# A change to a kernel

A Trainium2 kernel in raw Bass. Each change is traced through the code before it is run; then its result is given, and at the end why.

## The inputs

The reference program's inputs, by name, type and shape:

~~~text
x: float32 [8, 128, 256]
ctx_2048: float32 [8, 128, 256]
mask_Bx1x2048_fk1: float32 [8, 1, 256]
mask_BxS2_bk0: bool [8, 128]
L0_xattn_Wq: float32 [128, 128]
L0_xattn_bq: float32 [128]
L0_xattn_Wk: float32 [128, 128]
L0_xattn_bk: float32 [128]
L0_xattn_Wv: float32 [128, 128]
L0_xattn_bv: float32 [128]
L0_ffn_gate_w: float32 [256, 8]
L0_ffn_gate_b: float32 [8]
L0_ffn_w1: float32 [8, 256, 1024]
L0_ffn_b1: float32 [8, 1024]
L0_ffn_w2: float32 [8, 1024, 256]
L0_ffn_b2: float32 [8, 256]
L1_xattn_context_lens: int32 [1]
L1_xattn_Wq: float32 [256, 256]
L1_xattn_bq: float32 [256]
L1_xattn_gq: float32 [256]
L1_xattn_Wk: float32 [256, 256]
L1_xattn_bk: float32 [256]
L1_xattn_gk: float32 [256]
L1_xattn_Wv: float32 [256, 256]
L1_xattn_bv: float32 [256]
L1_xattn_Wk_img: float32 [256, 256]
L1_xattn_bk_img: float32 [256]
L1_xattn_gk_img: float32 [256]
L1_xattn_Wv_img: float32 [256, 256]
L1_xattn_bv_img: float32 [256]
L1_xattn_Wo: float32 [256, 256]
L1_xattn_bo: float32 [256]
L1_ffn_W1: float32 [1024, 256]
L1_ffn_b1: float32 [1024]
L1_ffn_W2: float32 [256, 1024]
L1_ffn_b2: float32 [256]
L1_ffn_s_act1: float32 [1]
L1_ffn_s_act2: float32 [1]
L2_xattn_Wq: float32 [256, 2048]
L2_xattn_Wk: float32 [256, 2048]
L2_xattn_Wv: float32 [256, 2048]
L2_xattn_Wo: float32 [2048, 256]
L2_ffn_W: float32 [256, 256]
L2_ffn_b: float32 [256]
L2_ffn_lora_A: float32 [8, 16, 256]
L2_ffn_lora_B: float32 [8, 256, 16]
L2_ffn_gate_w: float32 [8, 256]
L2_ffn_gate_b: float32 [8]
L3_ffn_attn_norm_w: float32 [256]
L3_ffn_q_w: float32 [2048, 256]
L3_ffn_k_w: float32 [512, 256]
L3_ffn_v_w: float32 [512, 256]
L3_ffn_o_w: float32 [256, 2048]
L3_ffn_q_norm_w: float32 [128]
L3_ffn_k_norm_w: float32 [128]
L3_ffn_ffn_norm_w: float32 [256]
L3_ffn_gate_w: float32 [8, 256]
L3_ffn_wg: float32 [8, 176, 256]
L3_ffn_wu: float32 [8, 176, 256]
L3_ffn_wd: float32 [8, 256, 176]
~~~

## The kernel

This version passes the check below. Parts that the changes do not touch are left out, as marked.

~~~python
from contextlib import ExitStack
import numpy as np
import concourse.bass as bass
from concourse import mybir
F32 = mybir.dt.float32
BF16 = mybir.dt.bfloat16
U8 = mybir.dt.uint8
U32 = mybir.dt.uint32
I32 = mybir.dt.int32
ALU = mybir.AluOpType
ACT = mybir.ActivationFunctionType
AX = mybir.AxisListType
B, T, D = 8, 128, 256
NT = B * T
# ... lines 15 to 26 left out
class Arena:
    def __init__(self, base):
        self.base, self.at = base, 0
    def view(self, shape, dtype=F32):
        n = int(np.prod(shape[1:]))
        words = {F32: n, BF16: (n + 1) // 2, U8: (n + 3) // 4}[dtype]
        assert self.at + words <= self.base.shape[1], (self.at + words, self.base.shape)
        flat = self.base[0:shape[0], self.at:self.at + words]
        self.at += words
        if dtype != F32:
            flat = flat.bitcast(dtype)
        if len(shape) == 2:
            return flat
        names = "abcdef"[:len(shape) - 1]
        return flat.rearrange(f"p ({' '.join(names)}) -> p {' '.join(names)}",
                              **dict(zip(names, shape[1:])))
def rows(ap, n=128):
    return ap.broadcast_to([n, ap.shape[-1]])
def build(nc, x, ctx, ctxT, mask, maskT, kvmask, a_wqT, a_wkT, a_wvT, a_bq, a_bk, a_bv, a_sel,
# ... lines 46 to 50 left out
    with ex:
# ... lines 52 to 55 left out
        P = ex.enter_context(nc.psum_tensor("P", [128, 8, 512], F32))
        X = sb("X", [128, B, D])
# ... lines 58 to 75 left out
        cst_p, cst_v = sem("cst_p"), sem("cst_v")
# ... lines 77 to 117 left out
        third.at = 8192
# ... lines 119 to 152 left out
        a_stk = [[sem(f"a_stk{p}{half}") for half in range(2)] for p in range(3)]
# ... lines 154 to 171 left out
        def s0_extra(eng, n, half):
            p, h0 = n % 3, 8 * half
            for e, S in enumerate((QS, KS)):
                eng.dma_start(S[p][72:90, h0:h0 + 8, :], SCRE[n, e].rearrange("r (a t) -> r a t", a=1)
                              .broadcast_to([18, 8, D])).then_inc(a_stk[p][half], 16)
        def s0_stack(sp, n, half):
# ... lines 178 to 181 left out
            done = a_stk[p][half]
# ... lines 183 to 207 left out
        def s0_pe(pe):
# ... lines 209 to 227 left out
            def scores(n, h):
                if h % 8 == 0:
                    pe.wait_ge(a_stk[n % 3][h // 8], 128 * (n // 3) + 128)
# ... lines 231 to 385 left out
        def s0_act(act):
            def queries_keys(n):
# ... lines 388 to 392 left out
                act.activation(qkb[:, 0, :], P[:, 5, 0:D], ACT.Identity, bias=bqs, scale=float(8.0 ** -0.5))
                act.activation(qkb[:, 1, :], P[:, 5, D:2 * D], ACT.Identity, bias=bqk[:, 1:2]).then_inc(a_qb, 1)
# ... lines 395 to 443 left out
        def s0_pool(pool):
# ... lines 445 to 488 left out
            for n in range(B + 3):
# ... lines 490 to 494 left out
                if n == 3:
                    pool.wait_ge(b_ld, 96)
                    pool.tensor_copy(upper, upperf).then_inc(cst_p, 1)
                    pool.memset(ones_b, 1.0).then_inc(cst_p, 1)
# ... lines 499 to 504 left out
        NB = 2 * NT // 128 + NE - 1
# ... lines 506 to 510 left out
        xg = [b2a.view([128, D]) for _ in range(4)]
# ... lines 512 to 523 left out
        combT = big3[0:NE, NT:2 * NT]
        b2w = sm.view([NE, D])
# ... lines 526 to 544 left out
        eb = b2a.view([1, NB]).bitcast(I32)
        XD = nc.dram_tensor("moe_x", (NT, D), F32, kind="Internal").ap()
        YD = nc.dram_tensor("moe_y", (2 * NT + 128 * NB, D), F32, kind="Internal").ap()
        (b_ld, b_lg, b_lgT, b_lt, b_LG, b_cT, b_cTs, b_up, b_h, b_dn, b_acc) = (
            sem("b_" + n) for n in "ld lg lgT lt LG cT cTs up h dn acc".split())
        b_w = [sem("b_w0"), sem("b_w1"), sem("b_w2")]
        b_rank, b_tr, b_pos, b_y, b_xt = a_mt, a_ot, a_m, a_o, a_x
        RANK0, TR0, POS0, Y0, XT0 = B, B, 3 * B, B, B
        b_sc = a_scr
        b_xg = [a_stk[0][0], a_stk[0][1], a_stk[1][0], a_stk[1][1]]
        b_ga = ((a_ld, 96), (a_msk, 32), (a_exd, 96), (a_mrow, 48 * B))
        b_xd, XD0 = a_stk[2][0], 256
        def gates(dve, c, on_exp, with_all, chosen=None):
            k = [14 * c]
            def step(ins):
                k[0] += 1
                ins.then_inc(g_step, 1)
                dve.wait_ge(g_step, k[0])
            def over_e(v):
                return v.rearrange("p (b a) -> p b a", a=1).broadcast_to([128, B, NE])
            step(dve.tensor_reduce(gm[:, 0], LG, AX.X, ALU.max))
            step(dve.tensor_tensor(ge, LG, over_e(gm[:, 0]), ALU.subtract))
            dve.wait_ge(g_exp, c + 1)
            v = (ge if on_exp else LG).rearrange("p b e -> p (b e)")
            mine = v.rearrange("p (b e a) -> p b e a", b=B, a=1).broadcast_to([128, B, NE, NE])
            other = (ge if on_exp else LG)
            o = other.rearrange("p b (a e) -> p b a e", a=1).broadcast_to([128, B, NE, NE])
            for g, op in ((0, ALU.is_gt), (1, ALU.is_equal)):
                t = dve.tensor_tensor(gt[g].rearrange("p (b e) f -> p b e f", b=B), o, mine, op)
            step(t)
            step(dve.tensor_tensor(gt[1].rearrange("p (b e) f -> p b (e f)", b=B),
                                   gt[1].rearrange("p (b e) f -> p b (e f)", b=B),
                                   low.rearrange("p (a n) -> p a n", a=1).broadcast_to([128, B, NE * NE]), ALU.mult))
            step(dve.tensor_tensor(gt[0], gt[0], gt[1], ALU.add))
            cf = comb.rearrange("p b e -> p (b e)")
            best = comb if chosen is None else chosen
            step(dve.tensor_reduce(cf, gt[0], AX.X, ALU.add))
            step(dve.tensor_scalar(best.rearrange("p b e -> p (b e)"), cf, 1.5, None, ALU.is_lt))
            step(dve.tensor_tensor(comb, best, ge, ALU.mult))
            step(dve.tensor_reduce(gm[:, 1], comb, AX.X, ALU.add))
            step(dve.tensor_reduce(gm[:, 2], ge, AX.X, ALU.add))
            step(dve.tensor_scalar(gm[:, 2], gm[:, 2], 1e-9 if with_all else 0.0, None, ALU.mult))
            step(dve.tensor_tensor(gm[:, 1], gm[:, 1], gm[:, 2], ALU.add))
            step(dve.reciprocal(gm[:, 3], gm[:, 1]))
            step(dve.tensor_tensor(comb, comb, over_e(gm[:, 3]), ALU.mult))
        def gates_act(act, c):
            act.wait_ge(g_step, 14 * c + 2)
            act.activation(ge, ge, ACT.Exp).then_inc(g_exp, 1)
        def logits_pe(pe, c, weights, loaded, pe_done, act_done, turned):
            pe.wait_ge(loaded[0], loaded[1])
            for t in range(2):
                pe.wait_ge(tb_ev, B * (c - 1) + 4 * t + 4)
                for k in range(KD):
                    m = pe.matmul(P[0:NE, 2 + t, :], weights[:, k, :], XNT[:, k, 512 * t:512 * t + 512],
                                  start=(k == 0), stop=(k == KD - 1))
                m.then_inc(pe_done, 1)
            for b in range(B):
                pe.wait_ge(act_done, b // 4 + 1)
                m = pe.transpose(P[:, 4, b * NE:b * NE + NE], lgT[:, b * T:b * T + T], idf[0:NE, 0:NE])
            m.then_inc(turned, 1)
        def logits_act(act, pe_done, act_done):
            for t in range(2):
                act.wait_ge(pe_done, t + 1)
                act.activation(lgT[:, 512 * t:512 * t + 512], P[0:NE, 2 + t, :], ACT.Copy).then_inc(act_done, 1)
        def s1_sp0(sp):
            for dst, src in ((gw, b_gate.rearrange("(k p) e -> p k e", p=128)), (gbb, rows(b_gateb)),
                             (low, rows(lower)), (upperf, b_upper), (b2w, b_b2),
                             (CT[:, :, 0:NT], ctxT.rearrange("(k p) n -> p k n", p=128))):
                sp.dma_start(dst, src).then_inc(b_ld, 16)
        def s1_rows(sp):
            sp.wait_ge(b_ld, 96)
            for b in range(B):
                sp.wait_ge(xn_ready, B + b + 1)
                sp.dma_start(XD[128 * b:128 * b + 128, :], XN[:, b, :]).then_inc(b_xd, 16)
                if b == B - 1:
                    sp.dma_start(part, b_part).then_inc(b_ld, 16)
                    sp.dma_start(steps, rows(b_steps)).then_inc(b_ld, 16)
        def s1_sp(sp):
            def weights1(j, e):
                sp.dma_start(w1x[j % 3], b_w1[bass.ds(e, 1)].rearrange("a p n -> p (a n)")).then_inc(b_w[j % 3], 16)
# ... lines 625 to 636 stand in the diff
                if j == 6:
                    sp.wait_ge(d_st, 2)
                    sp.dma_start(SCRM, d_am).then_inc(d_ld, 16)
                if j == 7:
                    sp.wait_ge(d_ld, 112)
                    sp.dma_start(d_all, rows(SCRM.rearrange("p a -> (p a)").rearrange("(o n) -> o n", o=1))).then_inc(d_ld, 16)
            sp.wait_ge(b_sc, 16 * NB)
            sp.wait_ge(b_dn, B + NB)
            for b in range(B):
                sp.dma_start(G2[:, b], YD[0:2 * NT, :].rearrange("(w b p) d -> b p w d", w=2, p=128)[b]).then_inc(
                    b_ga[b // 2][0], 16)
        def experts(eng, body):
            with eng.Fori(0, 3) as i:
                body(i, False)
            body(3, True)
        def ranks_pe(pe, done):
            seen = sel.rearrange("p b e -> p (b e)")
            pe.matmul(P[:, 7, 0:B * NE], upper, seen, start=True, stop=False)
            for b in range(B - 1):
                pe.matmul(P[:, 7, NE * b + NE:B * NE].rearrange("p (b e) -> p b e", e=NE), ones_b,
                          sel[:, b:b + 1, :].broadcast_to([128, B - 1 - b, NE]), start=False, stop=(b == B - 2))
            for b in range(B):
                m = pe.matmul(P[:, 6, 0:NE], ones_b, sel[:, b, :], start=(b == 0), stop=(b == B - 1))
            m.then_inc(done, 1)
        def slots_pe(pe, done):
            for i in range(2 * B):
# ... lines 663 to 668 stand in the diff
            pe.wait_ge(g_step, 7)
            pe.wait_ge(cst_p, 4)
            ranks_pe(pe, b_rank)
            pe.wait_ge(g_step, 14)
# ... lines 673 to 686 stand in the diff
                    pe.wait_ge(b_xt, XT0 + j - 1)
                for k in range(KD):
                    m = pe.transpose(P[:, 4 + j % 2, k * 128:k * 128 + 128], xg[j % 4][:, k * 128:k * 128 + 128], idf[:, :])
                m.then_inc(b_tr, 1)
            def up(j):
                pe.wait_ge(b_w[j % 3], 32 * (j // 3) + 32)
                pe.wait_ge(b_xt, XT0 + j + 1)
                if j >= 2:
                    pe.wait_ge(b_h, FC * (j - 1))
                for f in range(FC):
                    for k in range(KD):
                        m = pe.matmul(P[:, 2 * (j % 2) + f // 4, f % 4 * 128:f % 4 * 128 + 128],
                                      w1x[j % 3][:, k * F0 + f * 128:k * F0 + f * 128 + 128], xgT[j % 2][:, k, :],
                                      start=(k == 0), stop=(k == KD - 1))
                    m.then_inc(b_up, 1)
            def down(j):
                if j >= 2:
                    pe.wait_ge(b_y, Y0 + j - 1)
                for f in range(FC):
                    pe.wait_ge(b_h, FC * j + f + 1)
# ... lines 707 to 716 stand in the diff
                if j + 1 < NB:
                    up(j + 1)
                down(j)
        def s1_act(act):
            transposes_act(act, 1)
            logits_act(act, b_lg, b_lgT)
            gates_act(act, 0)
            act.wait_ge(b_cT, 1)
            for half in range(2):
                t = act.activation(combT[:, 512 * half:512 * half + 512], P[0:NE, 5 - half, :], ACT.Copy)
            t.then_inc(b_cTs, 1)
            for j in range(NB):
                for f in range(FC):
                    if f % 4 == 0:
                        act.wait_ge(b_up, FC * j + f + 4)
                    if f == 0 and j >= 2:
                        act.wait_ge(b_dn, B + j - 1)
                    act.activation(hT[j % 2][:, f, :], P[:, 2 * (j % 2) + f // 4, f % 4 * 128:f % 4 * 128 + 128],
                                   ACT.Gelu_apprx_tanh, bias=w1x[j % 3][:, 2 * F0 + f:2 * F0 + f + 1]).then_inc(b_h, 1)
        def route_dve(dve, pos, pos0, rank, rank0, loaded, at):
            k = [pos0]
            def step(ins):
                k[0] += 1
                ins.then_inc(pos, 1)
                dve.wait_ge(pos, k[0])
            def over_b(v):
                return v.rearrange("p (b a) -> p b a", a=1).broadcast_to([128, B, NE])
            def over_e(v):
                return v.rearrange("p (a e) -> p a e", a=1).broadcast_to([v.shape[0], B, NE])
            def over_j(v):
                return v.rearrange("p (i a) -> p i a", a=1).broadcast_to([128, 2 * B, NB])
            dve.wait_ge(rank, rank0 + 1)
            dve.wait_ge(loaded, at)
            step(dve.tensor_tensor(nb8, P[:, 6, 0:NE].rearrange("p (e a) -> p e a", a=1).broadcast_to([128, NE, NE]),
                                   over_e(heights), ALU.is_gt))
            step(dve.tensor_reduce(nb, nb8, AX.X, ALU.add))
            step(dve.tensor_tensor(lowb, low.rearrange("p (e f) -> p e f", e=NE), over_e(nb), ALU.mult))
            step(dve.tensor_reduce(base, lowb, AX.X, ALU.add))
            dve.tensor_tensor(nb, nb, base, ALU.add)
            step(dve.scalar_tensor_tensor(out=posm, in0=over_e(base), scalar=128.0,
                                          in1=P[:, 7, 0:B * NE].rearrange("p (b e) -> p b e", b=B),
                                          op0=ALU.mult, op1=ALU.add))
            dve.tensor_tensor(ends, nb[0:1].rearrange("p (a e) -> p a e", a=1).broadcast_to([1, NB, NE]),
                              blocks[0:1].rearrange("p (j a) -> p j a", a=1).broadcast_to([1, NB, NE]),
                              ALU.is_le)
            step(dve.tensor_tensor(posm, posm, sel, ALU.mult))
            dve.tensor_reduce(ebf, ends, AX.X, ALU.add)
            dve.tensor_reduce(pS, posm, AX.X, ALU.add)
            step(dve.tensor_reduce(pAB[:, 0, :], posm, AX.X, ALU.max))
            dve.tensor_tensor(pAB[:, 1, :], pS, pAB[:, 0, :], ALU.subtract)
            step(dve.tensor_scalar(eb, ebf, float(NE - 1), None, ALU.min))
            step(dve.tensor_scalar(jAB, pAB, 1.0 / 128.0, -127.0 / 256.0, ALU.mult, ALU.add))
            step(dve.tensor_scalar(jAB, jAB, ROUND, None, ALU.add))
            step(dve.tensor_scalar(jAB, jAB, ROUND, None, ALU.subtract))
            dve.scalar_tensor_tensor(out=lAB, in0=jAB, scalar=-128.0, in1=pAB, op0=ALU.mult, op1=ALU.add)
            step(dve.tensor_tensor(inblock[:, :, 0, :], blocks.rearrange("p (a j) -> p a j", a=1)
                                   .broadcast_to([128, 2 * B, NB]), over_j(jAB.rearrange("p w b -> p (w b)")), ALU.is_equal))
            dve.tensor_scalar(inblock[:, :, 1, :], inblock[:, :, 0, :], part[:, 0:1], None, ALU.mult)
            dve.tensor_tensor(inblock[:, :, 2, :], inblock[:, :, 0, :], over_j(tile16), ALU.mult)
            step(dve.tensor_tensor(inlane, lanes.rearrange("p (a l) -> p a l", a=1).broadcast_to([128, 2 * B, 128]),
                                   lAB.rearrange("p w (b a) -> p (w b) a", a=1).broadcast_to([128, 2 * B, 128]),
                                   ALU.is_equal))
            for p, w in ((pAB[:, 0, :], wA), (pAB[:, 1, :], wB)):
                step(dve.tensor_tensor(hit, posm, over_b(p), ALU.is_equal))
                step(dve.tensor_tensor(hit, hit, comb, ALU.mult))
                step(dve.tensor_reduce(w, hit, AX.X, ALU.add))
            dve.wait_ge(rank, rank0 + 2)
            held, lane, tile = (P[:, 1, NB * c:NB * c + NB] for c in range(3))
            dve.tensor_tensor(gone, held, part[:, 1:], ALU.mult)
            dve.tensor_copy(tokf, lane)
            dve.tensor_scalar(over, tile, float(B) - 0.5, -float(B), ALU.is_gt, ALU.mult)
            step(dve.tensor_scalar(hit.rearrange("p b e -> p (b e)")[:, 0:NB], tile, 128.0, None, ALU.mult))
            step(dve.tensor_tensor(tokf, tokf, hit.rearrange("p b e -> p (b e)")[:, 0:NB], ALU.add))
            dve.tensor_tensor(gone, part[:, 1:], gone, ALU.subtract)
            step(dve.scalar_tensor_tensor(out=iN, in0=over, scalar=128.0, in1=tokf, op0=ALU.mult, op1=ALU.add))
            step(dve.tensor_tensor(iS, tokf, gone, ALU.add))
        def s1_dve(dve):
            dve.wait_ge(b_lt, 1)
            dve.wait_ge(b_ld, 96)
            dve.tensor_tensor(LG, P[:, 4, 0:B * NE].rearrange("p (b e) -> p b e", b=B),
                              gbb.rearrange("p (a e) -> p a e", a=1).broadcast_to([128, B, NE]), ALU.add).then_inc(b_LG, 1)
# ... lines 798 to 806 stand in the diff
                    dve.wait_ge(b_up, FC * (j - 1))
                dve.tensor_copy(xgT[j % 2].rearrange("p k t -> p (k t)"), P[:, 4 + j % 2, 0:D]).then_inc(b_xt, 1)
            turned(0)
            turned(1)
            for j in range(NB):
                if j + 2 < NB:
                    turned(j + 2)
                prepare(dve, j)
                dve.wait_ge(b_dn, B + j + 1)
                dve.tensor_copy(ysb[j], P[:, 6 + j % 2, 0:D]).then_inc(b_y, 1)
        def first_half(dve, b):
            signal, at = b_ga[b // 2]
            dve.wait_ge(signal, at + 32)
            dve.scalar_tensor_tensor(out=X[:, b, :], in0=G2[:, b, 0, :], scalar=wA[:, b:b + 1], in1=X[:, b, :],
                                     op0=ALU.mult, op1=ALU.add).then_inc(b_acc, 1)
        def second_half(dve, b):
            dve.wait_ge(b_acc, B + 2 * b + 1)
            dve.scalar_tensor_tensor(out=X[:, b, :], in0=G2[:, b, 1, :], scalar=wB[:, b:b + 1], in1=X[:, b, :],
                                     op0=ALU.mult, op1=ALU.add).then_inc(b_acc, 1)
            ln_stats(dve, LN_FIRST + B + b, b % 2, b, (b_acc, B + 2 * b + 2))
        def routed_row(dve, b):
            second_half(dve, b)
            if b + 1 < B:
                first_half(dve, b + 1)
            ln_apply(dve, LN_FIRST + B + b, b % 2, b)
        def s1_pool(pool):
            def block_in(j):
                if j >= 4:
                    pool.wait_ge(b_tr, TR0 + j - 3)
                pool.indirect_dma_start(xg[j % 4], None, XD, bass.IndirectOffsetOnAxis(ap=iN[:, j:j + 1], axis=0)
                                        ).then_inc(b_xg[j % 4], 16)
            pool.wait_ge(b_rank, RANK0 + 1)
            for signal in (b_sc, *b_xg):
                pool.sem_clear(signal)
            pool.memset(sealed, 0.0).then_inc(cst_p, 1)
            pool.wait_ge(b_pos, POS0 + 22)
            pool.wait_ge(b_xd, XD0 + 16 * B)
            for j in range(4):
                block_in(j)
            for j in range(NB):
                if j + 4 < NB:
                    block_in(j + 4)
                if j == 0:
                    pool.wait_ge(b_pos, POS0 + 23)
                pool.wait_ge(b_y, Y0 + j + 1)
                pool.indirect_dma_start(YD, bass.IndirectOffsetOnAxis(ap=iS[:, j:j + 1], axis=0), ysb[j], None
                                        ).then_inc(b_sc, 16)
        def close_stage_pool(pool, s):
            for b in range(B):
                ln_rsqrt(pool, LN_FIRST + B * s + b, b % 2)
        def pairs(eng, steps):
            with eng.Fori(0, B // 2) as i:
                for step in steps:
                    for u in range(2):
                        step(u, 2 * i + u)
        def mine(n, k=1, j=None):
            return k * (n + 2) + (k if j is None else j)
        def before(n, k=1, j=None):
            return k * n + (k if j is None else j)
        def mine2(n, u, j):
            return 2 * (n - u) + 4 + 2 * (j - 1) + u + 1
        def before2(n, u):
            return mine2(n, u, 2) - 4
        ar2, ar3 = Arena(big2), Arena(big3)
        ar3.at = 2304
        c_qk, c_qn, c_junk = (ar2.view([128, 2, D]) for _ in range(3))
        c_qT = [ar2.view([128, 4, T]) for _ in range(2)]
        c_kb = [ar2.view([128, KD, 4, T]) for _ in range(2)]
        c_vp = [ar2.view([128, H, 32]) for _ in range(3)]
        c_one = ar2.view([128, 2, 32])
        c_OT, c_rzt = (ar2.view([128, KD, T]) for _ in range(2))
        d_xt = ar2.view([128, KD, T])
        d_xq = [ar2.view([128, KD, T], BF16) for _ in range(2)]
        d_hf = ar2.view([128, FC, T])
        d_hq = ar2.view([128, FC, T], BF16)
        d_tmp = ar2.view([128, D])
        cw = ar3.view([128, KD, 3 * D])
        cwo = ar3.view([128, KD, D])
        cbqk, cgqk = ar3.view([128, 2 * D]), ar3.view([128, 2 * D])
        cbv, cbo = ar3.view([128, D]), ar3.view([128, D])
        hm = sm.view([128, 4])
        after = Arena(big3)
        after.at = ar3.at
# ... lines 890 to 905 left out
        (c_ld, c_pj, c_tr, c_s, c_t, c_pv, c_y, c_qkf, c_v, c_qkn, c_mx, c_PTv, c_rz, c_o, c_x, c_ss, c_qkT, c_exp,
# ... lines 907 to 998 left out
        def s23_pe(pe):
# ... lines 1000 to 1027 left out
            def scores(h):
# ... lines 1029 to 1034 left out
                if h >= 2:
                    pe.wait_ge(c_PT, h - 1)
                    pe.wait_ge(c_PTv, h - 1)
# ... lines 1038 to 1048 left out
            def weigh(h):
                n, c = divmod(h, 2)
                pe.wait_ge(c_PT, h + 1)
                pe.wait_ge(c_PTv, h + 1)
# ... lines 1053 to 1063 left out
            def output(n):
                pe.wait_ge(c_o, 2 * n + 2)
# ... lines 1066 to 1135 left out
        def s23_act(act):
# ... lines 1137 to 1142 left out
            def exps(h):
                act.wait_ge(c_mx, h + 1)
                if h >= 2:
                    act.wait_ge(c_t, h - 1)
                for j in range(8):
                    t = act.activation(c_ex[h % 2][:, j, :], P[:, 2 + 2 * (h % 2) + j // 4, j % 4 * T:j % 4 * T + T],
                                       ACT.Exp, bias=c_m[h % 2][:, j:j + 1])
# ... lines 1150 to 1172 left out
            def relu(n, i):
# ... lines 1174 to 1176 left out
                for f in range(4):
                    t = act.activation(d_hf[:, 4 * i + f, :], P[:, FEED_BANK[n], f * T:f * T + T], ACT.Relu,
                                       bias=d_b1c[:, 4 * i + f:4 * i + f + 1], scale=d_sc[:, 12:13])
# ... lines 1180 to 1205 left out
        def s23_dve(dve):
            def bias(n):
                dve.wait_ge(c_pj, n + 1)
                if n > 0:
                    dve.wait_ge(c_ss, n)
                    dve.wait_ge(c_qkn, n)
                dve.tensor_tensor(c_qk.rearrange("p a d -> p (a d)"), P[:, QK_BANK[n], :], cbqk, ALU.add).then_inc(c_qkf, 1)
# ... lines 1213 to 1229 left out
            def maxima(h):
# ... lines 1231 to 1234 left out
                dve.tensor_reduce(c_m[h % 2], P[:, bank:bank + 2, :].rearrange("p a (j t) -> p (a j) t", t=T), AX.X,
                                  ALU.max, negate=True).then_inc(c_mx, 1)
            def copy_probs(h):
# ... lines 1238 to 1240 left out
                dve.tensor_copy(c_pt[h % 2][:, 4:8, :].rearrange("p j t -> p (j t)"),
                                P[:, 3 + 2 * (h % 2), :]).then_inc(c_PTv, 1)
            def divide(h):
                n, c = divmod(h, 2)
                dve.wait_ge(c_pv, h + 1)
                dve.reciprocal(c_rzt[:, c, :], P[:, 6, c * D + T:c * D + 2 * T]).then_inc(c_rz, 1)
                dve.wait_ge(c_rz, h + 1)
                if n > 0:
                    dve.wait_ge(c_y, n)
                dve.tensor_tensor(c_OT[:, c, :], P[:, 6, c * D:c * D + T], c_rzt[:, c, :], ALU.mult).then_inc(c_o, 1)
# ... lines 1251 to 1284 left out
            for w in WINDOWS:
# ... lines 1286 to 1294 left out
                if not odd:
# ... lines 1296 to 1303 left out
                    if 0 <= k + 2 < B:
                        bias(k + 2)
# ... lines 1306 to 1316 left out
        def s23_pool(pool):
# ... lines 1318 to 1333 left out
            def bias(n):
                pool.wait_ge(xn_ready, 2 * B + n + 1)
                pool.tensor_tensor(X[:, n, :], X[:, n, :], cbo, ALU.add).then_inc(c_cb, 1)
# ... lines 1337 to 1359 left out
            for w in WINDOWS:
# ... lines 1361 to 1372 left out
                else:
                    if 0 <= k < B:
                        bias(k)
# ... lines 1376 to 1388 left out
        def heads3(at):
            return big3[:, at:at + 512].rearrange("p (j t) -> p j t", j=4)
# ... lines 1391 to 1394 left out
        (e_ld, e_s, e_qk, e_v, e_t, e_pv, e_y, e_qkT, e_exp, e_PT, e_max, e_bias, e_rz, e_pn, e_vs, e_oT, e_x) = (
            sem("e_" + n) for n in "ld s qk v t pv y qkT exp PT max bias rz pn vs oT x".split())
        SCALE = float(HD ** -0.5)
# ... lines 1398 to 1437 left out
        (h_tab, h_h2, h_r1, h_qrd, h_k1, h_k2, h_krd, h_vs, h_max, h_bias, h_rz, h_pn, h_oT, h_hid, h_x,
         i_LG, i_a, i_acc) = dve_again = (
            a_zero, a_one, a_max, a_m, a_x, a_mp, a_mtc, a_exs, a_free, a_rz, a_o, a_tmq, c_qkf, c_v, c_qkn,
            c_rz, c_mx, c_PTv)
        h_qss, h_kss, h_qT, h_kT, h_exp, h_PT, h_yss, i_lgT, i_sl, h_s0 = act_again = (
            a_e, c_ss, c_qkT, c_exp, c_PT, d_h, b_lgT, b_cTs, b_h, a_ab)
# ... lines 1444 to 1501 left out
        def s47_pe(pe, last_rows):
# ... lines 1503 to 1533 left out
            def turn_probs4(m):
                pe.wait_ge(e_pn, m + 1)
# ... lines 1536 to 1786 left out
        def s47_act(act, last_rows):
# ... lines 1788 to 1794 left out
            def exps4(m):
                act.wait_ge(e_bias, m + 1)
                if m >= 2:
                    act.wait_ge(e_t, m - 1)
                for j in range(4):
                    t = act.activation(e_p[m % 2][:, j, :], P[:, 3 + m % 2, j * T:j * T + T], ACT.Exp,
                                       bias=e_bi[m % 2][:, j:j + 1], scale=SCALE, accum_out=e_z[m % 2][:, j:j + 1])
# ... lines 1802 to 1811 left out
            def exps_memory(G):
                if row_at(G, 9) is not None:
# ... lines 1814 to 1817 left out
                    act.activation(m_t, m_s, ACT.Exp, bias=m_mx, accum_out=m_z).then_inc(m_exp, 1)
# ... lines 1819 to 1872 left out
            def exps(m):
# ... lines 1874 to 1876 left out
                for j in range(4):
                    t = act.activation(h_pr[m % 2][:, j, :], P[:, 4 - 2 * (m % 2), j * T:j * T + T], ACT.Exp,
                                       bias=h_bi[m % 2][:, j:j + 1], scale=h_rq[:, m % 4, j:j + 1],
# ... lines 1880 to 1946 left out
        def s47_dve(dve, last_rows):
# ... lines 1948 to 1953 left out
            def maxima4(m):
                dve.wait_ge(e_s, m + 1)
                dve.tensor_reduce(e_mx[m % 2], P[:, 3 + m % 2, :].rearrange("p (j t) -> p j t", j=4), AX.X, ALU.max,
                                  negate=True).then_inc(e_max, 1)
                dve.wait_ge(e_max, m + 1)
                if m >= 2:
                    dve.wait_ge(e_exp, m - 1)
                dve.tensor_scalar(e_bi[m % 2], e_mx[m % 2], SCALE, None, ALU.mult).then_inc(e_bias, 1)
            def divide4(m):
                dve.wait_ge(e_exp, m + 1)
                dve.reciprocal(e_r[m % 2], e_z[m % 2]).then_inc(e_rz, 1)
                dve.wait_ge(e_rz, m + 1)
                dve.tensor_tensor(e_p[m % 2], e_p[m % 2], e_r[m % 2].rearrange("p (j a) -> p j a", a=1)
                                  .broadcast_to([128, 4, T]), ALU.mult).then_inc(e_pn, 1)
# ... lines 1968 to 2025 left out
            def early(G):
                for what, at in (("full", 5), ("lora", 8), ("memory", 11)):
                    if row_at(G, at) is not None:
                        b = row_at(G, at)
# ... lines 2030 to 2196 left out
                if m + 1 < NM:
                    maxima(m + 1)
                early(NM + m)
                if b > 0 and g == 1:
                    normalise(b - 1)
                if b + 1 < B and g == 2:
                    rotate_keys(b + 1)
                    divide(m + 1)
                if m + 3 < NM:
                    rotate_queries(m + 3)
                if m + 1 < NM and not (b + 1 < B and g == 2):
                    divide(m + 1)
                middle(NM + m)
                if b > 0 and g == 0:
                    hidden(b - 1)
                late(NM + m)
            copy_out(NM - 1)
            hidden(B - 1)
            normalise(B - 1)
        def s47_pool(pool):
            def row_rms(G):
                b = row_at(G, 11)
                if b is not None:
                    pool.wait_ge(h_s0, b + 1)
                    pool.tensor_scalar(h_sv[:, b:b + 1], h_ss[:, b:b + 1], 1.0 / D, EPS_RMS, ALU.mult, ALU.add).then_inc(
                        h_v0, 1)
                    pool.wait_ge(h_v0, b + 1)
                    pool.tensor_tensor(h_sr[:, b:b + 1], h_sv[:, b:b + 1], mhalf[:, 0:1], ALU.pow).then_inc(h_r0, 1)
            def variance(G):
                for what, at in (("full", 4), ("memory", 10), ("lora", 7)):
                    if row_at(G, at) is not None:
                        i = LN_AT[what, row_at(G, at)]
                        ln_rsqrt(pool, LN_FIRST + 4 * B + i, i % 2)
            def query_rms(m):
                pool.wait_ge(h_qss, m + 1)
                pool.tensor_scalar(h_qv[:, m % 4, :], h_qs[:, m % 4, :], HD * EPS_RMS, None, ALU.add).then_inc(h_qve, 1)
                pool.wait_ge(h_qve, m + 1)
                if m >= 4:
                    pool.wait_ge(h_exp, m - 3)
                pool.tensor_tensor(h_rq[:, m % 4, :], h_qv[:, m % 4, :], mhalf[:, 0:4], ALU.pow).then_inc(h_rqs, 1)
            def key_rms(b):
                pool.wait_ge(h_kss, b + 1)
                pool.tensor_scalar(h_kv, h_ks, 1.0 / HD, EPS_RMS, ALU.mult, ALU.add).then_inc(h_kve, 1)
                pool.wait_ge(h_kve, b + 1)
                if b > 0:
                    pool.wait_ge(h_krd, b)
                pool.tensor_tensor(h_rk, h_kv, mhalf[:, 0:4], ALU.pow).then_inc(h_rks, 1)
            def out_rms(b):
                pool.wait_ge(h_yss, b + 1)
                pool.tensor_scalar(h_yv, h_ys, 1.0 / D, EPS_RMS, ALU.mult, ALU.add).then_inc(h_yve, 1)
                pool.wait_ge(h_yve, b + 1)
                pool.tensor_tensor(h_yr, h_yv, mhalf[:, 0:1], ALU.pow).then_inc(h_yrs, 1)
            for m in range(NM):
                if m == CLEAR:
                    pool.wait_ge(e_pv, m)
                    again(pool, pool_again)
                    pool.wait_ge(e_pv, m + 1)
                row_rms(m)
                if m == LAST - 1:
                    key_rms(0)
                    query_rms(0)
                if m == LAST:
                    query_rms(1)
                variance(m)
            query_rms(2)
            for m in range(NM):
                b, g = divmod(m, 4)
                row_rms(NM + m)
                if m + 3 < NM:
                    query_rms(m + 3)
                if b > 0 and g == 0:
                    out_rms(b - 1)
                if b + 1 < B and g == 0:
                    key_rms(b + 1)
                variance(NM + m)
            out_rms(B - 1)
        NW = 6
        ir1 = Arena(big1)
        ir1.at = 4096
        i_w1 = [ir1.view([128, KD, 2 * I3]) for _ in range(NW)]
# ... lines 2277 to 2289 stand in the diff
        i_pos, IPOS0 = d_hs, 2 * B
        i_y, IY0 = d_yb, B
        i_xt, IXT0 = d_acc, B
        i_hc, IHC0 = e_PT, NM
        i_add, IADD0 = b_acc, 3 * B
        i_xd, IXD0 = d_ld, 128
        def s8_sp(sp):
            def weights1(j, e):
                sp.dma_start(i_w1[j % NW].rearrange("p k n -> p (k n)"),
                             i_wgu[bass.ds(e, 1)].rearrange("a p n -> p (a n)")).then_inc(i_w[j % NW], 16)
            def weights2(j, e):
                sp.dma_start(i_w2[j % NW].rearrange("p c d -> p (c d)"),
                             i_wd[bass.ds(e, 1)].rearrange("a p n -> p (a n)")).then_inc(i_w[j % NW], 16)
            sp.dma_start(i_gs, i_gate.rearrange("(k p) e -> p k e", p=128)).then_inc(i_ld, 16)
            for b in range(B):
                sp.wait_ge(xn_ready, 8 * B + b + 1)
                sp.dma_start(XD[128 * b:128 * b + 128, :], XN[:, b, :]).then_inc(i_xd, 16)
            sp.dma_start(part, b_part).then_inc(m_ld, 16)
            sp.dma_start(steps, rows(b_steps)).then_inc(m_ld, 16)
            sp.wait_ge(cst_p, 6)
# ... lines 2310 to 2315 stand in the diff
                if j >= NW:
                    sp.wait_ge(i_dn, j - NW + 1)
                weights2(j, e)
            sp.wait_ge(b_sc, 32 * NB)
            for b in range(B):
                sp.dma_start(G2[:, b], YD[0:2 * NT, :].rearrange("(w b p) d -> b p w d", w=2, p=128)[b]).then_inc(
                    b_ga[b // 2][0], 16)
            for b in range(B):
                sp.wait_ge(i_add, IADD0 + 2 * b + 2)
                sp.dma_start(out[b], X[:, b, :]).then_inc(ld_x, 16)
            sp.wait_ge(ld_x, 16 + 16 * B)
        def s8_pe(pe):
            transposes_pe(pe, 8, XN)
            logits_pe(pe, 8, i_gs, (i_ld, 16), i_lg, i_lgT, i_lt)
            pe.wait_ge(g_step, 21)
            ranks_pe(pe, i_rank)
            pe.wait_ge(cst_p, 6)
            pe.wait_ge(i_pos, IPOS0 + 13)
            slots_pe(pe, i_rank)
            def turn(j):
                pe.wait_ge(i_xs[j % NG], IXS0[j % NG] + 16 * (j // NG) + 16)
                if j >= 2:
                    pe.wait_ge(i_xt, IXT0 + j - 1)
                for k in range(KD):
                    m = pe.transpose(P[:, 4 + j % 2, k * 128:k * 128 + 128], i_xg[j % NG][:, k * 128:k * 128 + 128],
                                     idf[:, :])
                m.then_inc(i_tr, 1)
            def up(j):
                pe.wait_ge(i_w[j % NW], IW0[j % NW] + 32 * (j // NW) + 32)
                pe.wait_ge(i_xt, IXT0 + j + 1)
                if j < 2:
                    pe.wait_ge(i_pos, IPOS0 + 23)
                else:
                    pe.wait_ge(i_a, j - 1)
                for k in range(KD):
                    m = pe.matmul(P[:, j % 2, 0:2 * I3], xgT[j % 2][:, k, :], i_w1[j % NW][:, k, :], start=(k == 0),
                                  stop=(k == KD - 1))
                m.then_inc(i_up, 1)
            def turn_hidden(j):
                pe.wait_ge(i_a, j + 1)
                if j >= 2:
                    pe.wait_ge(i_hc, IHC0 + j - 1)
                for c in range(2):
                    m = pe.transpose(P[0:IC, 2 + j % 2, c * 128:c * 128 + 128], i_hs[j % 2][:, c * IC:c * IC + IC], idf[:, :])
                m.then_inc(i_th, 1)
            def down(j):
                pe.wait_ge(i_hc, IHC0 + j + 1)
                if j >= 2:
                    pe.wait_ge(i_y, IY0 + j - 1)
                for c in range(2):
                    m = pe.matmul(P[:, 6 + j % 2, 0:D], i_hT[j % 2][:, c, :], i_w2[j % NW][:, c, :], start=(c == 0),
                                  stop=(c == 1))
                m.then_inc(i_dn, 1)
            turn(0)
            turn(1)
            up(0)
            turn(2)
            up(1)
            turn_hidden(0)
            for j in range(NB):
                if j + 3 < NB:
                    turn(j + 3)
                if j + 2 < NB:
                    up(j + 2)
                if j + 1 < NB:
                    turn_hidden(j + 1)
                down(j)
        def s8_act(act):
            transposes_act(act, 8)
            logits_act(act, i_lg, i_lgT)
            gates_act(act, 1)
            def gate(j):
                act.wait_ge(i_up, j + 1)
                if j >= 2:
                    act.wait_ge(i_a, j - 1)
                act.activation(i_si[j % 2], P[:, j % 2, 0:I3], ACT.Silu).then_inc(i_sl, 1)
            def copy_hidden(j):
                act.wait_ge(i_th, ITH0 + j + 1)
                if j >= 2:
                    act.wait_ge(i_dn, j - 1)
# ... lines 2396 to 2405 left out
        def s8_dve(dve):
# ... lines 2407 to 2437 left out
            for b in range(B):
                signal, at = b_ga[b // 2]
                dve.wait_ge(signal, at + 64)
# ... lines 2441 to 2445 left out
        def s8_pool(pool):
            def block_in(j):
                if j >= NG:
                    pool.wait_ge(i_tr, ITR0 + j - NG + 1)
                pool.indirect_dma_start(i_xg[j % NG], None, XD, bass.IndirectOffsetOnAxis(ap=iN[:, j:j + 1], axis=0)
                                        ).then_inc(i_xs[j % NG], 16)
            pool.wait_ge(i_rank, IRANK0 + 1)
            for signal in i_xs[4:]:
                pool.sem_clear(signal)
            pool.memset(sealed, 0.0).then_inc(cst_p, 1)
# ... lines 2456 to 2479 left out
        def _(pool):
            pool.memset(mhalf[:, :], -0.5).then_inc(cst_p, 1)
            pool.memset(ones[:, :], 1.0).then_inc(cst_p, 1)
# ... lines 2483 to 2485 left out
            pool.wait_ge(cst_p, 2)
# ... lines 2487 to 2594 left out
~~~

## The check

Each version is built for the chip and then run in the instruction-level simulator with its race detector on. The run must end, and the outputs must be finite and agree with the reference within bounds. A version can fail by a data race, a semaphore race, a deadlock, NaN or inf, wrong values, a read of memory that it has not written, or a refusal by the build. The simulator fills memory that was never written with NaN and refuses most reads of bytes that still belong to an earlier tile.

## Change 1, to the kernel above

~~~diff
--- before.py
+++ after.py
@@ -625,12 +625,15 @@
             def weights2(j, e):
                 sp.dma_start(w2x[j % 3], b_w2[bass.ds(e, 1)].rearrange("a p (f d) -> p (a f) d", f=FC)).then_inc(
                     b_w[j % 3], 16)
+            sp.wait_ge(cst_p, 5)
             sp.wait_ge(b_pos, POS0 + 8)
             for j in range(NB):
                 e = sp.value_load(eb[0:1, j:j + 1], min_val=0, max_val=NE - 1)
                 if j >= 3:
                     sp.wait_ge(b_h, FC * (j - 2))
                 weights1(j, e)
+                if j == 1:
+                    sp.wait_ge(b_xg[0], 16)
                 if j >= 3:
                     sp.wait_ge(b_dn, B + j - 2)
                 weights2(j, e)
@@ -663,6 +666,7 @@
                 m = pe.matmul(P[:, 1, 0:3 * NB], inlane[:, i, :], inblock[:, i].rearrange("p c j -> p (c j)"),
                               start=(i == 0), stop=(i == 2 * B - 1))
             m.then_inc(done, 1)
+        BIAS = (4, 5, 2, 3)
         def s1_pe(pe):
             transposes_pe(pe, 1, XN)
             logits_pe(pe, 1, gw, (b_ld, 96), b_lg, b_lgT, b_lt)
@@ -673,14 +677,18 @@
             for b in range(B):
                 m = pe.transpose(P[0:NE, 5 - b // 4, b % 4 * T:b % 4 * T + T], comb[:, b, :], idf[:, :])
             m.then_inc(b_cT, 1)
+            def bias(b):
+                at = (b % 2) * D
+                pe.matmul(P[:, BIAS[b // 2], at:at + D], combT[:, b * T:b * T + T], b2w, start=True,
+                          stop=True).then_inc(b_dn, 1)
+            pe.wait_ge(b_cTs, 1)
+            for b in range(4):
+                bias(b)
             pe.wait_ge(cst_p, 5)
             pe.wait_ge(b_pos, POS0 + 13)
             slots_pe(pe, b_rank)
-            pe.wait_ge(b_cTs, 1)
-            for b in range(B):
-                if b >= 2:
-                    pe.wait_ge(b_acc, b - 1)
-                pe.matmul(P[:, 2 + b % 2, 0:D], combT[:, b * T:b * T + T], b2w, start=True, stop=True).then_inc(b_dn, 1)
+            for b in range(4, B):
+                bias(b)
             def turn(j):
                 pe.wait_ge(b_xg[j % 4], 16 * (j // 4) + 16)
                 if j >= 2:
@@ -707,10 +715,11 @@
                     m = pe.matmul(P[:, 6 + j % 2, 0:D], hT[j % 2][:, f, :], w2x[j % 3][:, f, :],
                                   start=(f == 0), stop=(f == FC - 1))
                 m.then_inc(b_dn, 1)
-            pe.wait_ge(b_acc, B)
+            pe.wait_ge(b_acc, 4)
             turn(0)
             turn(1)
             up(0)
+            pe.wait_ge(b_acc, B)
             for j in range(NB):
                 if j + 2 < NB:
                     turn(j + 2)
@@ -798,9 +807,10 @@
             dve.wait_ge(b_LG, 1)
             gates(dve, 0, True, False, sel)
             route_dve(dve, b_pos, POS0, b_rank, RANK0, b_ld, 128)
-            for b in range(B):
-                dve.wait_ge(b_dn, b + 1)
-                dve.tensor_tensor(X[:, b, :], X[:, b, :], P[:, 2 + b % 2, 0:D], ALU.add).then_inc(b_acc, 1)
+            for i in range(B // 2):
+                dve.wait_ge(b_dn, 2 * i + 2)
+                dve.tensor_tensor(X[:, 2 * i:2 * i + 2, :], X[:, 2 * i:2 * i + 2, :],
+                                  P[:, BIAS[i], :].rearrange("p (b d) -> p b d", b=2), ALU.add).then_inc(b_acc, 2)
             def turned(j):
                 dve.wait_ge(b_tr, TR0 + j + 1)
                 if j >= 2:
@@ -2277,13 +2287,13 @@
         i_w2 = [ir1.view([IC, 2, D]) for _ in range(NW)]
         i_si, i_hs = ([ir1.view([128, I3]) for _ in range(2)] for _ in range(2))
         i_hT = [ir1.view([IC, 2, 128]) for _ in range(2)]
-        i_xg = xg + [ir1.view([128, D]) for _ in range(2)]
+        i_xg = xg + [ir1.view([128, D]) for _ in range(6)]
         i_gs = sm.view([128, KD, NE])
         i_w = [sem("i_w0"), sem("i_w1"), i_z] + b_w
         IW0 = [0] * 3 + [32 * len(range(u, NB, 3)) for u in range(3)]
-        i_xs = b_xg + [a_stk[2][0], a_stk[2][1]]
+        i_xs = b_xg + [a_stk[2][0], a_stk[2][1], e_max, e_bias, e_rz, e_pn]
         NG = len(i_xg)
-        IXS0 = [16 * len(range(u, NB, 4)) for u in range(4)] + [0, 0]
+        IXS0 = [16 * len(range(u, NB, 4)) for u in range(4)] + [0] * 6
         i_rank, IRANK0 = b_lg, 2
         i_tr, ITR0 = b_lt, 1
         i_th, ITH0 = b_cT, 1
@@ -2310,6 +2320,8 @@
             sp.wait_ge(i_pos, IPOS0 + 8)
             for j in range(NB):
                 e = sp.value_load(eb[0:1, j:j + 1], min_val=0, max_val=NE - 1)
+                if j == 3:
+                    sp.wait_ge(i_xs[1], IXS0[1] + 16)
                 if j >= NW:
                     sp.wait_ge(i_up, j - NW + 1)
                 weights1(j, e)
~~~

### Trace

1. The hunks in order.
- a. `s1_sp`: new `sp.wait_ge(cst_p, 5)` at the top; new `sp.wait_ge(b_xg[0], 16)` at j == 1, before `weights2`.
- b. `BIAS = (4, 5, 2, 3)`, PSUM banks.
- c. `s1_pe`: bias matmuls 0..3 move before `slots_pe` into banks 4 and 5; 4..7 follow `slots_pe` into banks 2 and 3; two rows per bank at columns 0 and 256; the waits on `b_acc, b - 1` go.
- d. `b_acc` wait before `turn(0)` falls from 8 to 4; a wait for 8 is placed after `up(0)`.
- e. `s1_dve`: four adds of two rows each, waiting `b_dn` 2, 4, 6, 8, incrementing `b_acc` by 2.
- f. `i_xg` grows from 6 to 10 buffers; `i_xs` gains `e_max, e_bias, e_rz, e_pn`; `IXS0` gets six zeros.
- g. `s8_sp`: new `sp.wait_ge(i_xs[1], IXS0[1] + 16)` at j == 3.

2. Hunk a, ordering. `cst_p` counts 2 at the start, 4 after `upper` and `ones_b`, 5 at `pool.memset(sealed, 0.0)`, which follows the `sem_clear` of `b_xg`. So the SP wait on `b_xg[0]` comes after the clear. Can it deadlock? `block_in(0)` needs `b_pos` at POS0 + 22 and `b_xd` at XD0 + 128. `b_xd` comes from `s1_rows`; the call order of `s1_rows` and `s1_sp` is left out. `b_pos` comes from `route_dve`, which needs `slots_pe` and `b_ld` 128, none of which needs expert weights. No cycle forms in the printed lines.

3. Can a different increment meet `b_xg[0] >= 16`? The next increment is `block_in(4)`, behind `pool.wait_ge(b_tr, TR0 + 1)`, that is `turn(0)`, which itself waited for `b_xg[0] >= 16`. The first gather has fully landed before the second is issued, so 16 has one source.

4. Hunk c, early matmuls. B * NE: `over_e` broadcasts with B in NE's place, so NE = 8, NB = 16 + 7 = 23. Bias 0, 1 write bank 4 columns 0:256 and 256:512; bias 2, 3 write bank 5. Earlier users: the `comb` transposes write `P[0:NE, 5 - b // 4]`, read by ACT through `P[0:NE, 5 - half, :]`, with `b_cTs` incremented on the last copy. `pe.wait_ge(b_cTs, 1)` stands before bias 0. The `LG` read of bank 4 precedes `gates` by `dve.wait_ge(b_LG, 1)`, and PE waited `g_step` 14. During these matmuls `route_dve` reads banks 6 and 7 only. No conflict arises.

5. Two `start=True` groups in one bank. The Trainium skill, "PSUM — Partial Sum Buffer", states that a first matmul clears the written-bits of the bank, not the data. Each bias matmul has `start=True, stop=True` and nothing accumulates afterwards, so columns 0:256 survive the second matmul.

6. Late matmuls. Bias 4, 5 go to bank 2, bias 6, 7 to bank 3. The earlier contents were the logits, copied by `logits_act` and waited on by `pe.wait_ge(act_done, b // 4 + 1)`. DVE reads bank 1 meanwhile. Each bank half is written once, so the removed `b_acc, b - 1` waits, which guarded reuse of banks 2 and 3, have nothing left to guard. `b_dn` still reaches 8.

7. Hunk e. i = 0: `b_dn` 2, bank 4, rows 0, 1, `b_acc` 2. i = 1: `b_dn` 4, bank 5, `b_acc` 4. i = 2: `b_dn` 6, bank 2, rows 4, 5, `b_acc` 6. i = 3: `b_dn` 8, bank 3, `b_acc` 8. The mapping matches `BIAS[b // 2]`. The shape is [128, 2, 256] on both sides, with one PSUM input. The final count 8 matches `B + 2 * b + 1` in `second_half`.

8. Hunk d, the turns. `turn(0)` writes bank 4 and `turn(1)` bank 5; `b_acc >= 4` means both reads are done. DVE may then be reading banks 2 and 3, which are different banks.

9. `up(0)` before the wait for 8: does it hit bank 1, 2 or 3 too early? It writes `P[:, 2 * (j % 2) + f // 4]`, banks 0 and 1 for FC = 8; FC is left out. Bank 1 was read by `route_dve` (`held, lane, tile`), whose last PSUM reader is in a `step` waited on by DVE before the adds; `b_acc >= 4` follows. `up(0)` also waits `b_xt, XT0 + 1`, from `turned(0)`, issued after all four adds. `up(1)` writes banks 2 and 3 and stands after `pe.wait_ge(b_acc, B)`, which closes that reuse.

10. Hunk f, the clears. `s8_pool` runs `for signal in i_xs[4:]: pool.sem_clear(signal)` after `pool.wait_ge(i_rank, IRANK0 + 1)`, now over six semaphores, then raises `cst_p` to 6. So the zeros in `IXS0` hold. Are earlier uses ordered before the clear? `e_max`, `e_rz`: incremented and waited by DVE in `maxima4`, `divide4`. `e_bias`: waited by ACT in `exps4`. `e_pn`: waited by PE in `turn_probs4`. `i_rank` is raised by `ranks_pe` in `s8_pe`, after `pe.wait_ge(g_step, 21)`. That count comes from DVE's stage 8 `gates`, which waited `g_exp` from ACT's stage 8 `gates_act`. All three engines have passed their stage 4 waits, and the waited increments had fired. None of the four names appears in the printed `dve_again` or `act_again`; `pool_again` is left out.

11. Counts with NG = 10. `turn(0)`: `IXS0[0] + 16`, with `IXS0[0]` = 16 × 6 = 96 (j = 0, 4, …, 20). `turn(6)`: `e_max` 16. `turn(16)`: `e_max` 32, with `block_in(16)` behind `i_tr >= ITR0 + 7`, that is `turn(6)`. `turn(22)`: slot 2, 96 + 32 + 16 = 144, the third gather. PE waits `cst_p` 6 before any turn. The pool loop that calls `block_in` is left out; if it counts by NG, the sequence holds. The Trainium skill does not say whether a semaphore raised by engines may later serve GpSimd DMAs; the page "DMA: Bandwidth & Descriptors" asks that it be 0 at first DMA use, and the clear gives that.

12. Space. Four more views of 256 words, 4 KiB per partition, in `ir1` over `big1`. The sizes of `big1` and `I3` are left out, so neither the `Arena` assert nor overlap with other views can be summed. Each new buffer is written by `block_in` before `turn` reads it.

13. Hunk g. `sp.wait_ge(cst_p, 6)` precedes; `i_xs[1]` is `b_xg[1]`, not cleared here, base 96, target 112. `block_in(1)` needs no weights for j ≥ 3. The next increment, `block_in(11)`, waits `i_tr >= ITR0 + 2`, that is `turn(1)`, which waited for 112.

14. Weighing. No printed line gives a fault. The riskiest new accesses are the reuse of banks 4 and 5 by the turns, closed by `pe.wait_ge(b_acc, 4)`, and the clear of the four `e_` semaphores, closed by `pool.wait_ge(i_rank, IRANK0 + 1)`. Residual risk lies in the arena size, the unseen pool loop and the reused semaphores. The forecast is a pass.

Verdict before the run: it passes the check (chance of passing: 70 in 100).

### Result

The version passed the check. It also gave the right result on a Trainium2 chip.

## Why change 1 passed

A near version failed with a semaphore race:

~~~text
SemaphoreRace: SP (I-15129) waits for semaphore $144 a_stk00 >= 16 but is not ordered after Pool (I-1524) (cleared it to 0), which can make it false again: on hardware the wait may pass before that, after it, or never.
~~~

From that version to this one:

~~~diff
--- before.py
+++ after.py
@@ -626,4 +626,5 @@
                 sp.dma_start(w2x[j % 3], b_w2[bass.ds(e, 1)].rearrange("a p (f d) -> p (a f) d", f=FC)).then_inc(
                     b_w[j % 3], 16)
+            sp.wait_ge(cst_p, 5)
             sp.wait_ge(b_pos, POS0 + 8)
             for j in range(NB):
@@ -2291,5 +2292,5 @@
         i_w = [sem("i_w0"), sem("i_w1"), i_z] + b_w
         IW0 = [0] * 3 + [32 * len(range(u, NB, 3)) for u in range(3)]
-        i_xs = b_xg + [a_stk[2][0], a_stk[2][1], c_mx, c_PTv, c_rz, c_o]
+        i_xs = b_xg + [a_stk[2][0], a_stk[2][1], e_max, e_bias, e_rz, e_pn]
         NG = len(i_xg)
         IXS0 = [16 * len(range(u, NB, 4)) for u in range(4)] + [0] * 6
~~~

The rule comes from the message: a wait for a count raised after a clear, on a semaphore that an earlier stage had already raised to that count or more, must be ordered after the clear. The change adds a new waiter, `sp.wait_ge(b_xg[0], 16)`. `b_xg[0]` is `a_stk[0][0]`, the message's `a_stk00`, which stage 0 had already raised (`scores` waits for 128 and more) and which `s1_pool` clears with `pool.sem_clear(signal)`.

In the near version the only printed wait at the top of `s1_sp` was `sp.wait_ge(b_pos, POS0 + 8)`. That count comes from `route_dve`. DVE and Pool both start from `b_rank` at RANK0 + 1, but no printed line leads from the clear to `b_pos` at POS0 + 8. So the SP wait (I-15129) could be met by the old stage 0 count before the clear (I-1524), or by `block_in(0)` after it.

`sp.wait_ge(cst_p, 5)` closes this; the second hunk changes only which semaphores stage 8 reuses and does not touch `a_stk00`. The fifth increment is `pool.memset(sealed, 0.0).then_inc(cst_p, 1)`, issued after the clears. PE's wait on the same semaphore in `turn` was already protected by `pe.wait_ge(cst_p, 5)`.

An early pass would likely only issue `weights2` for j = 1 and both weight loads for j = 2 sooner, since SP does not read `xg` there; that effect on a chip is not run.

The trace in hindsight. Step 2 decided it: `cst_p` reaches 5 after the clear, so SP's wait on `b_xg[0]` follows it. Step 14 did not list that wait among the riskiest accesses, although the near version failed there.

Steps resting on left-out lines include: 2 (call order of `s1_rows` and `s1_sp`), 4 (NE = 8 inferred, so NB = 23 and the bases of 96 in steps 11 and 13), 9 (FC = 8 assumed), 10 (`pe_again`, `pool_again` and the call order of the stages), 11 (the loop calling `block_in`) and 12 (sizes of `big1` and `I3`). The pass settles the arena space, the pool loop and the absence of a deadlock; the chip run shows the reused `e_` semaphores serving gathers with a right result.

To carry over. When a change adds a wait on a reused semaphore that another engine clears, check that the newly waiting engine itself waits on a signal raised after the clear. This holds for a wait that only paces DMA issue as well.
